# A change to a kernel

A Trainium2 kernel in Tile. Each change is traced through the code before it is run; then its result is given, and at the end why.

## The inputs

From the reference program:

~~~python
kernel_name = 'mk_xattn_seq_d4_seqx_r4_b4bd35'
~~~

The reference program's inputs, by name, type and shape:

~~~text
x: float32 [4, 512, 512]
ctx_2048: float32 [4, 512, 512]
mask_Bx1xSxS2_ff0: float32 [4, 1, 512, 512]
mask_BxS2_ik0: int32 [4, 512]
L0_xattn_Wq: float32 [512, 512]
L0_xattn_bq: float32 [512]
L0_xattn_Wk: float32 [512, 128]
L0_xattn_bk: float32 [128]
L0_xattn_Wv: float32 [512, 128]
L0_xattn_bv: float32 [128]
L0_xattn_Wo: float32 [512, 512]
L0_xattn_bo: float32 [512]
L0_xattn_gamma: float32 [512]
L0_xattn_beta: float32 [512]
L1_xattn_ln1_w: float32 [512]
L1_xattn_ln1_b: float32 [512]
L1_xattn_ln2_w: float32 [512]
L1_xattn_ln2_b: float32 [512]
L1_xattn_maa_x: float32 [512]
L1_xattn_maa_w: float32 [512]
L1_xattn_maa_k: float32 [512]
L1_xattn_maa_v: float32 [512]
L1_xattn_maa_r: float32 [512]
L1_xattn_maa_g: float32 [512]
L1_xattn_maa_w1: float32 [512, 160]
L1_xattn_maa_w2: float32 [5, 32, 512]
L1_xattn_time_decay: float32 [512]
L1_xattn_decay_w1: float32 [512, 64]
L1_xattn_decay_w2: float32 [64, 512]
L1_xattn_faaaa: float32 [32, 16, 1]
L1_xattn_Wr: float32 [512, 512]
L1_xattn_Wk: float32 [512, 512]
L1_xattn_Wv: float32 [512, 512]
L1_xattn_Wg: float32 [512, 512]
L1_xattn_Wo: float32 [512, 512]
L1_xattn_gn_w: float32 [512]
L1_xattn_gn_b: float32 [512]
L1_xattn_fmaa_k: float32 [512]
L1_xattn_fmaa_r: float32 [512]
L1_xattn_fWk: float32 [512, 512]
L1_xattn_fWr: float32 [512, 512]
L1_xattn_fWv: float32 [512, 512]
L2_xattn_ln1_w: float32 [512]
L2_xattn_ln1_b: float32 [512]
L2_xattn_ln2_w: float32 [512]
L2_xattn_ln2_b: float32 [512]
L2_xattn_maa_x: float32 [512]
L2_xattn_maa_w1: float32 [512, 160]
L2_xattn_maa_w2: float32 [5, 32, 512]
L2_xattn_maa_stack: float32 [5, 512]
L2_xattn_time_decay: float32 [512]
L2_xattn_decay_w1: float32 [512, 64]
L2_xattn_decay_w2: float32 [64, 512]
L2_xattn_faaaa: float32 [32, 16]
L2_xattn_Wr: float32 [512, 512]
L2_xattn_Wk: float32 [512, 512]
L2_xattn_Wv: float32 [512, 512]
L2_xattn_Wg: float32 [512, 512]
L2_xattn_Wo: float32 [512, 512]
L2_xattn_gn_w: float32 [512]
L2_xattn_gn_b: float32 [512]
L2_xattn_ffn_maa_k: float32 [512]
L2_xattn_ffn_maa_r: float32 [512]
L2_xattn_ffn_Wk: float32 [512, 512]
L2_xattn_ffn_Wr: float32 [512, 512]
L2_xattn_ffn_Wv: float32 [512, 512]
L3_xattn_q_w: float32 [512, 512]
L3_xattn_q_b: float32 [512]
L3_xattn_kv_w: float32 [512, 1024]
L3_xattn_kv_b: float32 [1024]
L3_xattn_out_w: float32 [512, 512]
L3_xattn_out_b: float32 [512]
L3_xattn_postnorm_w: float32 [512]
L3_xattn_mlp_w1: float32 [512, 2048]
L3_xattn_mlp_b1: float32 [2048]
L3_xattn_mlp_w2: float32 [2048, 512]
L3_xattn_mlp_b2: float32 [512]
~~~

## The kernel

This version passes the check below. Parts that the changes do not touch are left out, as marked.

~~~python
from contextlib import ExitStack
import concourse.bass as bass
import concourse.tile as tile
from concourse import mybir
from concourse._compat import with_exitstack
from concourse.masks import make_identity
F32 = mybir.dt.float32
I32 = mybir.dt.int32
AF = mybir.ActivationFunctionType
ALU = mybir.AluOpType
AX = mybir.AxisListType
PSUM = bass.MemoryType.PSUM
P = 128
B, L, C = 4, 512, 512
KC = C // P
LT = L // P
HS = 16
TS = 256
BUFS = {"mix": 4, "cx": 3}
NW = 4
NVEC = 15
(V_MAAX, V_MAA, V_DECAY, V_LN1W, V_LN1B, V_GNW, V_GNB, V_LN2W, V_LN2B, V_FK, V_FR) = (
# ... lines 23 to 25 left out
def tile_xattn_rwkv_perceiver(ctx: ExitStack, tc: tile.TileContext, t: dict, out: bass.AP):
    nc = tc.nc
    const = ctx.enter_context(tc.tile_pool(name="const", bufs=1))
    xpool = ctx.enter_context(tc.tile_pool(name="xres", bufs=1))
    wpool = ctx.enter_context(tc.tile_pool(name="w", bufs=NW))
    ident = const.tile([P, P], F32, name="ident")
    make_identity(nc, ident)
    mhalf = const.tile([P, TS // 4], F32, name="mhalf")
    nc.gpsimd.memset(mhalf, -0.5)
    def group_mask(n, name):
        g = P // n
        m = const.tile([P, n], F32, name=name)
        nc.gpsimd.memset(m, 1.0)
        nc.gpsimd.affine_select(
            out=m, in_=m, compare_op=ALU.is_ge, fill=0.0, base=0, pattern=[[-g, n]], channel_multiplier=1
        )
        nc.gpsimd.affine_select(
            out=m, in_=m, compare_op=ALU.is_ge, fill=0.0, base=g - 1, pattern=[[g, n]], channel_multiplier=-1
        )
        return m
    mask16 = group_mask(8, "mask16")
    xn = [[xpool.tile([P, C], F32, name=f"x_{b}_{lt}") for lt in range(LT)] for b in range(B)]
    def load_w(src, name):
        w = wpool.tile([P, KC, C], F32, tag="w", name=name)
        nc.sync.dma_start(w, src.rearrange("(k p) n -> p k n", p=P))
        return w
    def row_bcast(pool, src, n, name):
        r = pool.tile([P, n], F32, name=name)
        nc.sync.dma_start(r, src[None, :].to_broadcast([P, n]))
        return r
    def mm(ps, pairs):
        for i, (lhsT, rhs) in enumerate(pairs):
            nc.tensor.matmul(ps, lhsT, rhs, start=(i == 0), stop=(i == len(pairs) - 1))
    def inv_sqrt(pool, var, n, scale, eps, tag):
        r = pool.tile([P, n], F32, tag=tag, name=tag)
        nc.vector.tensor_scalar(r, var, scale, eps, ALU.mult, ALU.add)
        nc.gpsimd.tensor_tensor(r, r, mhalf[:, :n], ALU.pow)
        return r
    def layer_norm(pool, tiles, eps, dst):
        n = len(tiles)
        mv = pool.tile([P, n, 2], F32, tag="ln_mv", name="ln_mv")
        for i, x in enumerate(tiles):
            st = pool.tile([P, 6], F32, tag="ln_st", name="ln_st", bufs=2)
            nc.vector.bn_stats(st, x)
            nc.vector.bn_aggr(mv[:, i, :], st)
        rstd = inv_sqrt(pool, mv[:, :, 1], n, 1.0, eps, "ln_rs")
        for i, x in enumerate(tiles):
            nc.vector.tensor_scalar(dst[i], x, mv[:, i, 0:1], rstd[:, i : i + 1], ALU.subtract, ALU.mult)
    psum = {}
    def psum_tile(shape, name):
        pool, tag = psum["p"]
        return pool.tile(shape, F32, tag=tag, name=name)
    def layer0(ahead, ep):
        NG, NKV, HD = 4, 8, 16
        NR = 4
        with (
            tc.tile_pool(name="l0c", bufs=1) as cp,
            tc.tile_pool(name="l0b", bufs=2) as bp,
            tc.tile_pool(name="l0s", bufs=2) as sp,
            tc.tile_pool(name="l0ps", bufs=7, space=PSUM) as ps_s,
            tc.tile_pool(name="l0po", bufs=1, space=PSUM) as ps_o,
        ):
            wk = cp.tile([P, KC, P], F32, name="wk")
            nc.sync.dma_start(wk, t["L0_Wk"].rearrange("(k p) n -> p k n", p=P))
            bk = cp.tile([P, 1], F32, name="bk")
            nc.sync.dma_start(bk, t["L0_bk"][:, None])
            bq = cp.tile([P, NG], F32, name="bq")
# ... lines 93 to 95 left out
            pm2 = cp.tile([P, 2], F32, name="pm2")
            nc.vector.tensor_reduce(pm2, par, AX.X, ALU.add)
            bkm = cp.tile([P, 2], F32, name="bkm")
            nc.vector.tensor_scalar(bkm, pm2, bk, None, ALU.mult)
            one2 = cp.tile([P, 2], F32, name="one2")
# ... lines 101 to 105 left out
            mxs = cp.tile([P, 2, LT, P], F32, name="mxs")
            nc.gpsimd.memset(mxs, 0.0)
            st = {}
            FIRST, PIECE, TURN, SUMS, LAST = range(5)
            def halves(ps, pairs):
                for i, (lhsT, rhs) in enumerate(pairs):
                    if i == len(pairs) // 2:
                        yield 1, PIECE
                    nc.tensor.matmul(ps, lhsT, rhs, start=(i == 0), stop=(i == len(pairs) - 1))
            def loads(b):
                nonlocal wq, wv, bv
                d = st[b] = {"q": [None] * NG, "nm": [None] * LT, "nmT": [None] * LT, "o2": None}
                cT = d["cT"] = wpool.tile([P, KC, L], F32, tag="w", name="cT")
# ... lines 119 to 122 left out
                xT = d["xT"] = wpool.tile([P, KC, L], F32, tag="w", name="xT")
                nc.sync.dma_start(xT, t["xT"][:, b * L : (b + 1) * L].rearrange("(k p) n -> p k n", p=P))
                if wv is None:
                    wv = cp.tile([P, KC, P], F32, name="wv")
# ... lines 127 to 129 left out
            def mask(b, lt):
                nm = st[b]["nm"][lt] = bp.tile([P, L], F32, tag="nm", name="nm", bufs=5)
                nc.sync.dma_start(nm, t["mask0"][b, 0, lt * P : (lt + 1) * P, :])
            def residual(b):
                nonlocal wo, bo, gamma, beta
                if wo is None:
                    wo = load_w(t["L0_Wo"], "l0_wo")
                    bo = row_bcast(cp, t["L0_bo"], C, "bo")
                    gamma = row_bcast(cp, t["L0_gamma"], C, "gamma")
                    beta = row_bcast(cp, t["L0_beta"], C, "beta")
                for lt in range(LT):
                    nc.sync.dma_start(xn[b][lt], t["x"][b, lt * P : (lt + 1) * P, :])
                st[b]["rows"] = bo, gamma, beta
            def rows_again(b):
                rows = wpool.tile([P, KC, C], F32, tag="w", name="rows")
                for i, n in enumerate(("bo", "gamma", "beta")):
                    nc.sync.dma_start(rows[:, i], t["L0_" + n][None, :].to_broadcast([P, C]))
                st[b]["rows"] = rows[:, 0], rows[:, 1], rows[:, 2]
                st[b]["o3"] = sp.tile([P, LT, KC, P], F32, tag="aT", name="o3s", bufs=5)
            def keys(b):
                d = st[b]
                km = d["km"] = bp.tile([P, 2, L], F32, tag="km", name="km")
                pk = ps_s.tile([P, L], F32, tag="s", name="pk")
                yield from halves(pk, [(wk[:, k, :], d["cT"][:, k, :]) for k in range(KC)])
                for a in range(2):
                    nc.scalar.activation(
                        km[:, a, :], pk, AF.Identity, bias=bkm[:, a : a + 1], scale=pm2[:, a : a + 1]
                    )
            def vals(b):
                d = st[b]
                vp = d["vp"] = bp.tile([P, LT, NKV, 2 * HD], F32, tag="vp", name="vp")
                nc.gpsimd.memset(vp, 0.0)
                nc.gpsimd.memset(vp[:, :, :, HD : HD + 1], 1.0)
                pv = ps_s.tile([P, LT, NKV, HD], F32, tag="s", name="pv")
                for s in range(LT):
# ... lines 165 to 174 left out
            def query(b, g):
                d = st[b]
                q = d["q"][g] = bp.tile([P, L], F32, tag="q", name="q", bufs=3)
                pq = ps_s.tile([P, L], F32, tag="s", name="pq")
                yield from halves(pq, [(wq[:, k, g * P : (g + 1) * P], d["xT"][:, k, :]) for k in range(KC)])
                nc.scalar.activation(q, pq, AF.Identity, bias=bq[:, g : g + 1], scale=0.25)
            def maskT(b, s):
                d = st[b]
                pt = ps_s.tile([P, L], F32, tag="s", name="ptm")
                for lt in range(LT):
                    nc.tensor.transpose(pt[:, lt * P : (lt + 1) * P], d["nm"][lt][:, s * P : (s + 1) * P], ident)
                nmT = d["nmT"][s] = bp.tile([P, L], F32, tag="nmT", name="nmT", bufs=5)
                nc.scalar.copy(nmT, pt)
            def scores(u):
# ... lines 189 to 191 left out
                for r in range(NR):
                    rs = slice(32 * r, 32 * r + 32)
                    psc = ps_s.tile([P, L], F32, tag="s", name="psc")
                    nc.tensor.matmul(
                        psc,
                        d["q"][g][rs, lt * P : (lt + 1) * P],
                        d["km"][rs, a, :],
                        start=True,
                        stop=True,
                        tile_position=(32 * r, 0),
                    )
                    ps.append(psc)
                for r in range(NR):
                    sc = sp.tile([P, L], F32, tag="sc", name="sc", bufs=1)
                    c = 32 * r + HD * (1 - a)
                    nc.vector.tensor_tensor_reduce(
                        sc, ps[r], d["nm"][lt], 1.0, -3.0e38, ALU.add, ALU.max, mxs[:, a, lt, c : c + 1]
                    )
            def lowered(u):
                b, g, a, _ = u
                d = st[b]
                pt = ps_s.tile([P, LT, P], F32, tag="s", name="pmx")
                for lt in range(LT):
                    nc.tensor.transpose(pt[:, lt, :], mxs[:, a, lt, :], ident)
                q2 = d["q2", a] = sp.tile([P, L], F32, tag="q2", name="q2")
                nc.vector.tensor_tensor(q2, d["q"][g], pt.rearrange("p l q -> p (l q)"), ALU.subtract)
            def turned(u, s, aT):
                b, g, a, _ = u
                d = st[b]
                w = sp.tile([P, NR, L], F32, tag="aT", name="aT", bufs=5)
                aT.append(w)
                nmT = d["nmT"][s]
                n = NR if u == units[-1] else 1
                for r in range(NR):
                    rs = slice(32 * r, 32 * r + 32)
                    pst = ps_s.tile([P, L], F32, tag="s", name="pst")
                    nc.tensor.matmul(
                        pst,
                        d["km"][rs, a, s * P : (s + 1) * P],
                        d["q2", a][rs, :],
                        start=True,
                        stop=True,
                        tile_position=(32 * r, 0),
                    )
                    if r < n:
                        nc.vector.tensor_tensor(w[:, r, :], pst, nmT, ALU.add)
                    else:
                        nc.scalar.copy(w[:, r, :], pst)
                if n < NR:
                    nc.gpsimd.tensor_tensor(
                        w[:, n:, :], w[:, n:, :], nmT[:, None, :].to_broadcast([P, NR - n, L]), ALU.add
                    )
            def weights(s, aT):
                w = aT[s].rearrange("p r l -> p (r l)")
                nc.scalar.activation(w, w, AF.Exp)
            def values(u, aT, po, s):
                b, g, a, _ = u
                for r in range(NR):
                    nc.tensor.matmul(
                        po[32 * r : 32 * r + 32, :],
                        st[b]["vp"][:, s, 2 * r + a, :],
                        aT[s][:, r, :],
                        start=(s == 0),
                        stop=(s == LT - 1),
                        tile_position=(0, 32 * r),
                    )
            def outputs(u, po):
                b, g, a, _ = u
                d = st[b]
                o1 = sp.tile([P, L], F32, tag="o1", name="o1")
                nc.scalar.copy(o1, po)
                yield 1, PIECE
                pn = ps_s.tile([P, LT, NR, 2 * HD], F32, tag="s", name="pn")
                for lt in range(LT):
                    nc.tensor.transpose(
                        pn[:, lt].rearrange("p r d -> p (r d)"), o1[:, lt * P : (lt + 1) * P], ident
                    )
                yield 0, LAST
                if d["o2"] is None:
                    d["o2"] = [
                        sp.tile([P, NR, 2, NG, HD], F32, tag="o2", name="o2", bufs=2 * LT) for _ in range(LT)
                    ]
                rs = sp.tile([P, LT, NR], F32, tag="rs", name="rs")
                nc.vector.reciprocal(rs, pn[:, :, :, HD])
                for lt in range(LT):
                    nc.vector.tensor_tensor(
                        d["o2"][lt][:, :, a, g, :],
                        pn[:, lt, :, :HD],
                        rs[:, lt, :, None].to_broadcast([P, NR, HD]),
                        ALU.mult,
                    )
            def finish(b, lt):
                x = xn[b][lt]
                bo, gamma, beta = st[b]["rows"]
                final = b + 1 == B
                nc.gpsimd.tensor_tensor(x, x, bo, ALU.add)
                o2 = st[b]["o2"][lt].rearrange("p r a g d -> p (r a g d)")
                pt = ps_s.tile([P, KC, P], F32, tag="s", name="pt2")
                for k in range(KC):
                    nc.tensor.transpose(pt[:, k, :], o2[:, k * P : (k + 1) * P], ident)
                y = st[b]["o3"][:, lt] if final else sp.tile([P, KC, P], F32, tag="o1", name="o3")
                nc.scalar.copy(y, pt)
                yield (1 + lt if final else 2), PIECE
                pp = ps_s.tile([P, C], F32, tag="s", name="pp")
                pairs = [(y[:, k, :], wo[:, k, :]) for k in range(KC)]
                if final:
                    mm(pp, pairs)
                else:
                    yield from halves(pp, pairs)
                yield 0, LAST
                nc.vector.tensor_tensor(x, pp, x, ALU.add)
                if not final:
                    yield 1, LAST
                mv = ep.tile([P, 2, 2], F32, tag="mv_mix", name="ln_mv")[:, 0]
                s6 = ep.tile([P, 6], F32, tag="ln_st", name="ln_st", bufs=4)
                nc.vector.bn_stats(s6, x)
                nc.vector.bn_aggr(mv, s6)
                rstd = inv_sqrt(ep, mv[:, 1:2], 1, 1.0, 1e-6, "rs_mix")
                yield 1, LAST
                nc.vector.tensor_scalar(x, x, mv[:, 0:1], rstd, ALU.subtract, ALU.mult)
                nc.gpsimd.tensor_tensor(x, x, gamma, ALU.mult)
                nc.gpsimd.tensor_tensor(x, x, beta, ALU.add)
            units = [(b, g, a, lt) for b in range(B) for g in range(NG) for a in range(2) for lt in range(LT)]
            NU = len(units) // B
            todo = {}
            def later(i, ph, f, *args):
                todo.setdefault((i, ph), []).append(lambda: f(*args))
            def spread(i, gen):
                at = next(gen, None)
                if at:
                    later(i + at[0], at[1], spread, i + at[0], gen)
            def piece(i, f, *args):
                later(i, PIECE, lambda: spread(i, f(*args)))
            def values_of(u, aT, s, box):
                if s == 0:
                    box.append(ps_o.tile([P, L], F32, tag="o", name="po"))
                values(u, aT, box[0], s)
            def outputs_of(i, u, box):
                spread(i, outputs(u, box[0]))
            for b in range(B):
                o = b * NU
                ld = loads(b)
                if b == 0:
                    for _ in ld:
                        pass
                    for lt in range(LT):
                        mask(b, lt)
                    for gen in (keys(b), query(b, 0)):
                        for _ in gen:
                            pass
                    piece(0, vals, b)
                    for s in range(LT):
                        later(1 + s, PIECE, maskT, b, s)
                else:
                    later(o - 29, LAST, next, ld)
                    later(o - 16, LAST, next, ld)
                    piece(o - 14, keys, b)
                    piece(o - 10, vals, b)
                    piece(o - 4, query, b, 0)
                    for s in range(LT):
                        later(o - 4 + s, LAST, mask, b, s)
                        later(o + 2 + s, PIECE, maskT, b, s)
                later(o + 2, LAST, residual, b)
                for g in range(1, NG):
                    piece(o + (2, 6, 14)[g - 1], query, b, g)
                for lt in range(LT):
                    n = o + NU + (10 + LT * lt if b + 1 < B else 11)
                    piece(n, finish, b, lt)
            later((B - 1) * NU + 27, LAST, rows_again, B - 1)
            psum["p"] = ps_s, "s"
            next(ahead)
            later(NU + 2, LAST, next, ahead)
            for n in range(6):
                later((B - 1) * NU + (17, 18, 19, 20, 22, 24)[n], PIECE if n in (2, 5) else LAST, next, ahead)
            for i in range(len(units) + 20):
                if i < len(units):
                    u = units[i]
                    scores(u)
                    if u[3] == LT - 1:
# ... lines 371 to 381 left out
    def recurrent(lp, ep):
        NI = 4
        NT = TS // P
        units = [(li, b, hf) for li in (1, 2) for b in range(B) for hf in range(L // TS)]
        orders = {1: "wkvrg", 2: "kwvrg"}
        G = 2 * NI
        TP = TS // 2
        EARLY, SOON, MID, LATE = range(4)
        mp = sp = pvr = pyp = W = A = None
        k32 = group_mask(32, "k32")
        ksel = lp.tile([P, 4, 32], F32, name="ksel")
        nc.vector.tensor_copy(ksel, k32[:, None, :].to_broadcast([P, 4, 32]))
        kself = ksel.rearrange("p a h -> p (a h)")
        g32 = lp.tile([P, 32], F32, name="g32")
        nc.vector.tensor_reduce(g32, ident.rearrange("p (a h) -> p h a", a=4), AX.X, ALU.add)
        gm32 = lp.tile([P, 32], F32, name="gm32")
        nc.vector.tensor_scalar(gm32, g32, 1.0 / HS, None, ALU.mult)
        vsel = lp.tile([P, 32, 4], F32, name="vsel")
        nc.vector.tensor_copy(vsel, g32[:, :, None].to_broadcast([P, 32, 4]))
        vself = vsel.rearrange("p h a -> p (h a)")
        gsel = lp.tile([P, 4, 32], F32, name="gsel")
        nc.vector.tensor_copy(gsel, g32[:, None, :].to_broadcast([P, 4, 32]))
        gself = gsel.rearrange("p a h -> p (a h)")
        gmean = lp.tile([P, P], F32, name="gmean")
        nc.vector.tensor_scalar(gmean, gself, 1.0 / HS, None, ALU.mult)
        rp = lp.tile([P, TS], F32, name="rp")
        nc.gpsimd.memset(rp, 0.0)
        stT = lp.tile([P, KC, B, 2], F32, name="stT")
        nc.sync.dma_start(stT, t["stT"].rearrange("(k p) b r -> p k b r", p=P))
        yield
        small = {}
        def load_small(li):
            n = f"L{li}_"
            d = small[li] = {}
            vec = d["vec"] = lp.tile([P, KC, NVEC], F32, tag="vec", name=n + "vec", bufs=2)
            nc.sync.dma_start(vec, t[n + "vec"].rearrange("(k p) v -> p k v", p=P))
            vk = d["vk"] = lp.tile([P, NI, NVEC], F32, tag="veck", name=n + "veck", bufs=2)
            nc.sync.dma_start(vk, t[n + "vec"].rearrange("(p i) v -> p i v", i=NI))
            u = d["u"] = lp.tile([P, NI], F32, tag="u", name=n + "u", bufs=2)
            nc.sync.dma_start(u, t[n + "u"].rearrange("h (a i) -> (h a) i", i=NI))
            vp = lp.tile([P, NI, NVEC], F32, tag="vecp", name=n + "vecp", bufs=1)
# ... lines 423 to 426 left out
            gn = d["gn"] = lp.tile([P, NI, 2], F32, tag="gnv", name=n + "gn", bufs=2)
            nc.vector.tensor_scalar(gn, vp[:, :, V_GNW : V_GNB + 1], 0.5, None, ALU.mult)
            w1 = d["w1"] = lp.tile([P, KC, 160], F32, tag="w1", name=n + "w1")
            nc.sync.dma_start(w1, t[n + "maa_w1"].rearrange("(k p) n -> p k n", p=P))
            w2 = d["w2"] = lp.tile([P, C], F32, tag="w2", name=n + "w2")
            nc.sync.dma_start(w2, t[n + "maa_w2"][0:4].rearrange("f d c -> (f d) c"))
            dw1 = d["dw1"] = lp.tile([P, KC, 64], F32, tag="dw1", name=n + "dw1")
            nc.sync.dma_start(dw1, t[n + "decay_w1"].rearrange("(k p) n -> p k n", p=P))
            dw2 = d["dw2"] = lp.tile([96, C], F32, tag="dw2", name=n + "dw2")
# ... lines 436 to 439 left out
        def perm(w, i):
            return w.rearrange("p (m i) -> p i m", i=NI)[:, i]
        def flat(a):
            return a.rearrange("p a l -> p (a l)")
        def pairs(a):
            return a.rearrange("p i (m o) -> p i o m", o=2)
        def firsts(a):
            return a[:, :, :TP]
        def seconds(a):
            return a[:, :, TP:]
        def stats(tag, tiles):
            mv = ep.tile([P, NT, 2], F32, tag="mv_" + tag, name="ln_mv")
            for i, x in enumerate(tiles):
                s6 = ep.tile([P, 6], F32, tag="ln_st", name="ln_st", bufs=4)
                nc.vector.bn_stats(s6, x)
                nc.vector.bn_aggr(mv[:, i, :], s6)
            nm = mv[:, :, 0]
            nc.vector.tensor_scalar(nm, nm, -1.0, None, ALU.mult)
            rstd = inv_sqrt(ep, mv[:, :, 1], NT, 1.0, 1e-5, "rs_" + tag)
            nc.gpsimd.tensor_tensor(nm, nm, rstd, ALU.mult)
            return nm, rstd
        def scaled(tag, tiles, nm, rstd):
            if mp:
                z = mp.tile([P, NT, C], F32, tag=tag, name="z", bufs=BUFS[tag])
            else:
                z = wpool.tile([P, 2, NT, C], F32, tag="w", name="z0")[:, 0]
            for i, x in enumerate(tiles):
                nc.scalar.activation(
                    z[:, i], x, AF.Identity, bias=nm[:, i : i + 1], scale=rstd[:, i : i + 1]
                )
            return z
        def turned(z, vec, xa, wi, bi):
            for k in range(0, KC, 2):
                pt = psum_tile([P, 2, NT, P], "ptn")
                for a in range(2):
                    for i in range(NT):
                        nc.tensor.transpose(pt[:, a, i, :], z[:, i, (k + a) * P : (k + a + 1) * P], ident)
                for a in range(2):
                    nc.scalar.activation(
                        xa[:, k + a],
                        pt[:, a].rearrange("p i l -> p (i l)"),
                        AF.Identity,
                        bias=vec[:, k + a, bi : bi + 1],
                        scale=vec[:, k + a, wi : wi + 1],
                    )
        def added(dst, src):
            nc.gpsimd.dma_start(dst, src, accum_op=ALU.add)
        def shift(sx, cur, before):
            nc.gpsimd.tensor_tensor(sx[:, :, 1:], cur[:, :, : TS - 1], cur[:, :, 1:], ALU.subtract)
            nc.gpsimd.tensor_tensor(sx[:, :, 0], before, cur[:, :, 0], ALU.subtract)
        st = {}
        def mixes(q):
            li, b, hf = units[q]
            n = f"L{li}_"
            if li not in small:
# ... lines 495 to 499 left out
            cur = lp.tile([P, KC, TS], F32, tag="xa", name="xa")
# ... lines 501 to 506 left out
            last = d["last"] = ep.tile([P, KC], F32, tag="last", name="last")
            nc.scalar.copy(last, cur[:, :, TS - 1])
            yield -11 if q == 1 else -9, MID
            if mp:
                sx = mp.tile([P, KC, TS], F32, tag="sx", name="sx", bufs=1)
            else:
                both = wpool.tile([P, 2, KC, TS], F32, tag="w", name="sx0")
# ... lines 514 to 516 left out
            if mp:
                mix = mp.tile([P, KC, TS], F32, tag="mix", name="mixx", bufs=BUFS["mix"])
# ... lines 519 to 523 left out
            th = lp.tile([P, 2, TS], F32, tag="th", name="th")
# ... lines 525 to 539 left out
            def second(pair):
                for x in pair:
                    ms[x] = mp.tile([P, KC, TS], F32, tag="mix", name="mix_" + x, bufs=BUFS["mix"])
                for k in range(0, KC, 2):
                    pms = {x: psum_tile([P, 2, TS], "pmm") for x in pair}
                    for a in range(2):
                        for x in pair:
                            f = order.index(x)
                            r, w = (32 * f, c["w2"]) if f < 4 else (64, c["dw2"])
                            nc.tensor.matmul(
                                pms[x][:, a, :],
                                w[r : r + 32, (k + a) * P : (k + a + 1) * P],
                                th[r : r + 32, f // 4, :],
                                start=True,
                                stop=True,
                                tile_position=(r, 0),
                            )
# ... lines 557 to 562 left out
            def mixed(pair):
                for x in pair:
                    nc.vector.tensor_tensor(ms[x], ms[x], sx, ALU.mult)
                    if q:
                        added(ms[x], cur)
                    else:
                        nc.vector.tensor_tensor(ms[x], ms[x], cur, ALU.add)
            def product(x):
                dst = d[x] = mp.tile(full, F32, tag="o_" + x, name="o_" + x, bufs=1 if x == "v" else 2)
# ... lines 572 to 604 left out
            def gated():
                for dst, pm in gates:
                    nc.vector.scalar_tensor_tensor(dst, dst, 1.0, pm, ALU.add, ALU.mult)
# ... lines 608 to 614 left out
            if hf == 0:
                S = d["S"] = sp.tile([P, NI, HS], F32, tag="S", name="S")
# ... lines 617 to 622 left out
            td = sp.tile([64, TS], F32, tag="td", name="td", bufs=1)
# ... lines 624 to 626 left out
            w = d["w"] = mp.tile(full, F32, tag="o_w", name="o_w", bufs=1)
# ... lines 628 to 646 left out
            else:
                ruk = mp.tile(full, F32, tag="mix", name="ruk", bufs=BUFS["mix"])
# ... lines 649 to 652 left out
            if q > 0:
                ruk = mp.tile(full, F32, tag="mix", name="ruk", bufs=BUFS["mix"])
# ... lines 655 to 659 left out
            k, r = d["k"], d["r"]
            nc.gpsimd.tensor_tensor(ruk, ruk, k, ALU.mult)
            rk = mp.tile([P, NI, TP], F32, tag="rk", name="rk", bufs=1)
            nc.vector.tensor_tensor(rk, seconds(r), firsts(k), ALU.mult)
            D = d["D"] = mp.tile([P, NI, TP], F32, tag="D", name="D", bufs=1)
# ... lines 665 to 677 left out
            al = sp.tile([P, TS], F32, tag="al", name="al", bufs=1)
# ... lines 679 to 684 left out
            y = d["y"] = mp.tile(full, F32, tag="y", name="y")
            nc.gpsimd.tensor_tensor(y, d["v"], al[:, None, :].to_broadcast(full), ALU.mult)
            nc.gpsimd.tensor_tensor(seconds(y), seconds(y), rk, ALU.add)
            if q == 0:
                product("g")
# ... lines 690 to 692 left out
        def repeated(q, e):
            vr = vrs[q, e] = pvr.tile([P, 4, 2, TS], F32, tag="vr", name="vr")
            v = st[q]["v"]
            for a in range(4):
                rs = slice(32 * a, 32 * a + 32)
                nc.tensor.matmul(
                    vr[:, a].rearrange("p f l -> p (f l)"),
                    vself[rs],
                    flat(v[rs, 2 * e : 2 * e + 2, :]),
                    start=True,
                    stop=True,
                    tile_position=(32 * a, 0),
                )
        kvs, ys = {}, {}
        def begun(g):
            q, e, i = place(g)
            d = st[q]
            if units[q][2]:
                d["S"] = st[q - 1]["S"]
            kv = kvs[g] = mp.tile([P, 8, TP + 1], F32, tag="kv", name="kv")
# ... lines 713 to 725 left out
        def place(g):
            q, j = divmod(g, G)
            return q, j // NI, j % NI
        def quarters(kv):
            return kv.rearrange("p (q f) l -> p q f l", f=2)
        def states(q):
            return st[q]["S"].rearrange("p i (q e f) -> p i e q f", e=2, f=2)
        def scan(g):
            q, e, i = place(g)
            d = st[q]
            kv = kvs.pop(g)
            nc.vector.tensor_tensor_scan(flat(kv), flat(W[g % 2]), flat(kv), 0.0, ALU.mult, ALU.add)
            if units[q][2] == 0:
                nc.vector.tensor_copy(states(q)[:, i, e], quarters(kv)[:, :, :, TP])
            for h in range(2):
                y = ys[g, h] = mp.tile([P, 4, 2, TP], F32, tag="ry", name="ry", bufs=4)
# ... lines 742 to 747 left out
        def summed(g):
            q, e, i = place(g)
            d = st[q]
            if i == 0:
                d["py"] = pyp.tile([P, 2, TS], F32, tag="y", name="py")
# ... lines 753 to 762 left out
        def taken(g):
            q, e, i = place(g)
            ye = st[q]["y"][:, 2 * e : 2 * e + 2, :]
            nc.vector.tensor_tensor(ye, st[q]["py"], ye, ALU.add)
        def outputs(q):
            li, b, hf = units[q]
            n = f"L{li}_"
            c, d = small[li], st[q]
            y = d["y"]
            NQ = TS // 4
# ... lines 773 to 775 left out
            mean = sp.tile([P, TS], F32, tag="mean", name="mean", bufs=1)
# ... lines 777 to 780 left out
            sq = mp.tile(full, F32, tag="cx", name="sq", bufs=BUFS["cx"])
# ... lines 782 to 795 left out
            rstd = sp.tile([P, NQ], F32, tag="gn_rs", name="gn_rs")
            nc.vector.tensor_scalar(rstd, var, 1.0, 1e-5, ALU.mult, ALU.add)
            yield 11, EARLY
            nc.gpsimd.tensor_tensor(rstd, rstd, mhalf[:, :NQ], ALU.pow)
            yield 12, LATE
            for a in range(4):
                rs = slice(32 * a, 32 * a + 32)
                nc.scalar.copy(rp[rs, NQ * a : NQ * a + NQ], rstd[rs])
            yield 13, EARLY
            pm = psum_tile([P, TS], "pbc")
            mm(pm, [(gself, rp)])
            bc = sp.tile([P, TS], F32, tag="mean", name="bc", bufs=1)
# ... lines 808 to 811 left out
            yg = mp.tile(full, F32, tag="cx", name="yg", bufs=BUFS["cx"])
            for i in range(NI):
# ... lines 814 to 819 left out
                )
            nc.gpsimd.tensor_tensor(yg, yg, d["g"], ALU.mult)
            yield 15, MID
            wo = wpool.tile([P, NI, C], F32, tag="w", name=n + "wo")
# ... lines 824 to 836 left out
        def channels(q):
            li, b, hf = units[q]
            n = f"L{li}_"
            vec, d = small[li]["vec"], st[q]
# ... lines 841 to 845 left out
            cur = mp.tile([P, KC, TS], F32, tag="xc", name="xc", bufs=1)
            turned(z, vec, cur, V_LN2W, V_LN2B)
            last = d["lastc"] = sp.tile([P, KC], F32, tag="lastc", name="lastc")
            nc.scalar.copy(last, cur[:, :, TS - 1])
            yield 22, MID
            sx = mp.tile([P, KC, TS], F32, tag="sxc", name="sxc", bufs=1)
            shift(sx, cur, stT[:, :, b, 0] if hf == 0 else st[q - 1]["lastc"])
            def shifted(name, i):
                dst = mp.tile([P, KC, TS], F32, tag="cx", name=name, bufs=BUFS["cx"])
                for k in range(KC):
                    nc.scalar.activation(dst[:, k], sx[:, k], AF.Copy, scale=vec[:, k, i : i + 1])
                added(dst, cur)
                return dst
            yield 23, EARLY
            xk = shifted("xk", V_FK)
# ... lines 861 to 863 left out
            kk = mp.tile([P, KC, TS], F32, tag="cx", name="kk", bufs=BUFS["cx"])
# ... lines 865 to 900 left out
        def follow(q, at, gen):
            g, ph = at
            steps.setdefault((G * q + g, ph), []).append((q, gen))
        follow(0, at, first)
        for q in range(len(units)):
            if q > 0:
                follow(q, (-13 if q == 1 else -11, LATE), mixes(q))
            follow(q, (9, EARLY), outputs(q))
            follow(q, (19, LATE), channels(q))
        end = G * len(units)
        with (
            tc.tile_pool(name="rm", bufs=2) as mp,
            tc.tile_pool(name="rs", bufs=2) as sp,
            tc.tile_pool(name="rpv", bufs=1, space=PSUM) as pvr,
            tc.tile_pool(name="rpy", bufs=1, space=PSUM) as pyp,
            tc.tile_pool(name="rpp", bufs=3, space=PSUM) as pp,
        ):
            psum["p"] = pp, "p"
            W = [mp.tile([P, 8, TP + 1], F32, tag=f"W{i}", name=f"W{i}", bufs=1) for i in range(2)]
            A = mp.tile([P, 8, TP + 1], F32, tag="A", name="A", bufs=1)
            for z in (*W, A):
                nc.gpsimd.memset(z[:, :, 0:1], 0.0)
            for g in range(at[0], end + 28):
                if 0 < g <= end:
# ... lines 925 to 927 left out
                if 0 <= g < end:
                    scan(g)
                if 0 < g < end - 2 and g % NI == NI - 2:
                    repeated(*place(g + 2)[:2])
                for ph in (EARLY, SOON, MID, LATE):
                    for q, gen in steps.pop((g, ph), ()):
                        at = next(gen, None)
                        if at:
                            follow(q, at, gen)
                    if ph == MID and 0 < g <= end and g % NI == 0:
                        taken(g - 1)
    def layer3():
        NH, HD, N = 16, 32, 2 * L
        NB = N // P
        NR = 4
        T2 = 2 * P
        with (
            tc.tile_pool(name="l3c", bufs=1) as cp,
            tc.tile_pool(name="l3b", bufs=1) as bp,
            tc.tile_pool(name="l3s", bufs=2) as sp,
            tc.tile_pool(name="l3ps", bufs=7, space=PSUM) as ps_s,
            tc.tile_pool(name="l3po", bufs=1, space=PSUM) as ps_o,
        ):
            cols = cp.tile([P, KC, 3], F32, name="cols3")
# ... lines 952 to 954 left out
            ones = cp.tile([P, 32], F32, name="ones")
            nc.gpsimd.memset(ones, 1.0)
            zeros = cp.tile([P, L], F32, name="zeros")
            nc.gpsimd.memset(zeros, 0.0)
            ob = row_bcast(cp, t["L3_ob"], C, "ob")
            b1 = cp.tile([P, 4 * KC], F32, name="b1")
# ... lines 961 to 963 left out
            def begin(b):
                d = st[b]
                cT = d["cT"] = bp.tile([P, KC, L], F32, tag="cT", name="cT")
                nc.sync.dma_start(cT, t["ctxT"][:, b * L : (b + 1) * L].rearrange("(k p) n -> p k n", p=P))
                mi = sp.tile([P, L], I32, tag="sc", name="mi")
                nc.sync.dma_start(mi, t["mask3"][b : b + 1, :].to_broadcast([P, L]))
                nm = bp.tile([P, L], F32, tag="nm", name="nm", bufs=2)
                nc.vector.tensor_scalar(nm, mi, 0.0, 1e30, ALU.is_equal, ALU.mult)
                d["nm"] = nm, zeros
                mci = bp.tile([P, LT], I32, tag="mci", name="mci", bufs=2)
                nc.sync.dma_start(mci, t["mask3"][b].rearrange("(s p) -> p s", p=P))
                mc = d["mc"] = bp.tile([P, LT], F32, tag="mc", name="mc", bufs=2)
                nc.vector.tensor_scalar(mc, mci, 0.0, -1e30, ALU.is_equal, ALU.mult)
                xT = d["xT"] = bp.tile([P, KC, L], F32, tag="xT", name="xT")
                for k in range(KC):
                    pt = ps_s.tile([P, L], F32, tag="s", name="ptx")
                    for i in range(LT):
                        nc.tensor.transpose(pt[:, i * P : (i + 1) * P], xn[b][i][:, k * P : (k + 1) * P], ident)
                    nc.scalar.copy(xT[:, k, :], pt)
                    if k % 2:
                        yield
            def prep(b, m):
                d = st[b]
                ms = slice(m * P, (m + 1) * P)
                w3 = {}
                for x in "qkv":
                    w3[x] = bp.tile([P, KC, P], F32, tag="w3" + x, name="w3" + x)
                    nc.sync.dma_start(w3[x], t["L3_W" + x][:, ms].rearrange("(k p) n -> p k n", p=P))
                q = d["q", m] = bp.tile([P, L], F32, tag="q", name="q", bufs=3)
                pm = ps_s.tile([P, L], F32, tag="s", name="pq")
                mm(pm, [(w3["q"][:, k, :], d["xT"][:, k, :]) for k in range(KC)])
                nc.scalar.activation(q, pm, AF.Identity, bias=cols[:, m, 0:1], scale=-1.0 / HD)
                yield
                kT = d["k", m] = bp.tile([P, 2, L], F32, tag="kT", name="kT", bufs=3)
                v = d["v", m] = bp.tile([P, NB, P], F32, tag="v", name="v", bufs=3)
                for a, src in enumerate((d["cT"], d["xT"])):
                    pm = ps_s.tile([P, L], F32, tag="s", name="pk")
                    mm(pm, [(w3["k"][:, k, :], src[:, k, :]) for k in range(KC)])
                    nc.scalar.activation(kT[:, a, :], pm, AF.Identity, bias=cols[:, m, 1:2])
                    yield
                    pm = ps_s.tile([P, LT, P], F32, tag="s", name="pv")
                    for j in range(LT):
                        mm(pm[:, j, :], [(src[:, k, j * P : (j + 1) * P], w3["v"][:, k, :]) for k in range(KC)])
                    nc.vector.tensor_tensor(
                        v[:, a * LT : (a + 1) * LT, :],
                        pm,
                        vb[:, None, ms].to_broadcast([P, LT, P]),
                        ALU.add,
                    )
                    yield
            def row_scores(lhsT, rhs, name):
                ps = []
                for r in range(NR):
                    rs = slice(32 * r, 32 * r + 32)
                    psc = ps_s.tile([P, L], F32, tag="s", name=name)
                    nc.tensor.matmul(psc, lhsT[rs], rhs[rs], start=True, stop=True, tile_position=(32 * r, 0))
                    ps.append(psc)
                return ps
            def least(u, lt, a):
                b, m = u
                d = st[b]
                if (lt, a) == (0, 0):
                    d["mx", m] = sp.tile([P, 2, LT, NR], F32, tag="mx", name="mx", bufs=2)
                mx = d["mx", m]
                ps = row_scores(d["q", m][:, lt * P : (lt + 1) * P], d["k", m][:, a, :], "psc")
                for r in range(NR):
                    sc = sp.tile([P, L], F32, tag="sc", name="sc", bufs=2)
                    nc.vector.tensor_tensor_reduce(
                        sc,
                        ps[r],
                        d["nm"][a],
                        1.0,
                        mx[:, 0, lt, r : r + 1] if a else 3.0e38,
                        ALU.add,
                        ALU.min,
                        mx[:, a, lt, r : r + 1],
                    )
            def spread(u):
                b, m = u
                d = st[b]
                mb = d["mb"] = sp.tile([P, NR, L], F32, tag="mb", name="mb", bufs=1)
                for r in range(NR):
                    pb = ps_s.tile([P, L], F32, tag="s", name="pb")
                    for lt in range(LT):
                        nc.tensor.transpose(
                            pb[:, lt * P : (lt + 1) * P], d["mx", m][:, 1, lt, r : r + 1].to_broadcast([P, P]), ident
                        )
                    nc.scalar.copy(mb[:, r, :], pb)
            def turned(u, s):
                b, m = u
                d = st[b]
                ps = row_scores(d["k", m][:, s // LT, s % LT * P : (s % LT + 1) * P], d["q", m], "pst")
                w = d["w", s] = sp.tile([P, NR, L], F32, tag="aT", name="aT", bufs=3)
                for r in range(NR):
                    nc.vector.tensor_tensor(w[:, r, :], ps[r], d["mb"][:, r, :], ALU.subtract)
                wf = w.rearrange("p r l -> p (r l)")
                if s < LT:
                    nc.scalar.activation(wf, wf, AF.Exp, bias=d["mc"][:, s : s + 1], scale=-1.0)
                else:
                    nc.scalar.activation(wf, wf, AF.Exp, scale=-1.0)
                if s == 1:
                    acc = d["acc"] = sp.tile([P, NR, L], F32, tag="acc", name="acc", bufs=1)
                    nc.gpsimd.tensor_tensor(acc, d["w", 0], w, ALU.add)
                elif s > 1:
                    nc.gpsimd.tensor_tensor(d["acc"], d["acc"], w, ALU.add)
            def columns(po, lhsT, rhs, **kw):
                for r in range(NR):
                    nc.tensor.matmul(
                        po[32 * r : 32 * r + 32, :], lhsT(r), rhs[:, r, :], tile_position=(0, 32 * r), **kw
                    )
            def values(u, s):
                b, m = u
                d = st[b]
                if s == 0:
                    d["po"] = ps_o.tile([P, L], F32, tag="o", name="po")
                v = d["v", m]
                columns(
                    d["po"], lambda r: v[:, s, 32 * r : 32 * r + 32], d["w", s], start=(s == 0), stop=(s == NB - 1)
                )
                if s == NB - 1:
                    if "y" not in d:
                        d["y"] = bp.tile([P, KC, L], F32, tag="y", name="y")
                    nc.scalar.copy(d["y"][:, m, :], d["po"])
            def divided(u):
                b, m = u
                d = st[b]
                pn = ps_s.tile([P, L], F32, tag="s", name="pn")
                columns(pn, lambda r: ones, d["acc"], start=True, stop=True)
                rs = sp.tile([P, L], F32, tag="sc", name="rs")
                nc.vector.reciprocal(rs, pn)
                y = d["y"][:, m, :]
                nc.vector.tensor_tensor(y, y, rs, ALU.mult)
            def finish(b):
                d = st[b]
                y = d["y"]
                wo = load_w(t["L3_Wo"], "l3_wo")
                nTs, aos = [], []
                for lt in range(LT):
                    pm = ps_s.tile([P, C], F32, tag="s", name="pout")
                    mm(pm, [(y[:, k, lt * P : (lt + 1) * P], wo[:, k, :]) for k in range(KC)])
                    x = xn[b][lt]
                    ao = sp.tile([P, C], F32, tag="ao", name="ao", bufs=4)
                    nc.vector.tensor_tensor(ao, pm, ob, ALU.add)
                    nc.vector.tensor_tensor(ao, ao, x, ALU.add)
                    sq = sp.tile([P, C], F32, tag="sc", name="sq")
                    ss = sp.tile([P, 1], F32, tag="ss", name="ss")
                    nc.scalar.activation(sq, ao, AF.Square, accum_out=ss)
                    rstd = inv_sqrt(sp, ss, 1, 1.0 / C, 1e-6, "rms")
                    nc.vector.tensor_scalar(ao, ao, rstd, None, ALU.mult)
                    nc.gpsimd.tensor_tensor(x, x, b2, ALU.add)
                    aos.append(ao)
                    yield
                for h in range(L // T2):
                    nT = bp.tile([P, KC, T2], F32, tag="nT", name="nT", bufs=2)
                    for k in range(0, KC, 2):
                        pt = ps_s.tile([P, 2, 2, P], F32, tag="s", name="ptn")
                        for e in range(2):
                            for i in range(2):
                                nc.tensor.transpose(
                                    pt[:, e, i, :], aos[2 * h + i][:, (k + e) * P : (k + e + 1) * P], ident
                                )
# ... lines 1125 to 1134 left out
                for h in range(L // T2):
                    nT = nTs[h]
                    for j in range(4):
                        m1 = load_w(t["L3_W1"][:, j * C : (j + 1) * C], f"l3_m1_{j}")
                        hT = bp.tile([P, KC, T2], F32, tag="hT", name="hT", bufs=2)
                        for m in range(0, KC, 2):
                            pm = ps_s.tile([P, 2, T2], F32, tag="s", name="ph")
                            for e in range(2):
                                mm(pm[:, e, :], [(m1[:, k, (m + e) * P : (m + e + 1) * P], nT[:, k, :]) for k in range(KC)])
                            for e in range(2):
                                i = j * KC + m + e
                                nc.scalar.activation(
                                    hT[:, m + e, :], pm[:, e, :], AF.Gelu_apprx_tanh, bias=b1[:, i : i + 1]
                                )
                            yield
                        m2 = load_w(t["L3_W2"][j * C : (j + 1) * C, :], f"l3_m2_{j}")
                        for i in range(2):
                            lt = 2 * h + i
                            pm = ps_s.tile([P, C], F32, tag="s", name="po2")
                            mm(pm, [(hT[:, k, i * P : (i + 1) * P], m2[:, k, :]) for k in range(KC)])
                            nc.vector.tensor_tensor(xn[b][lt], pm, xn[b][lt], ALU.add)
                            if j == 3:
                                nc.sync.dma_start(out[b, lt * P : (lt + 1) * P, :], xn[b][lt])
                            yield
            def chain(*gens):
                for x in gens:
                    yield from x
            def piece(*gens):
                return any(next(x, NB) is None for x in gens)
            units = [(b, m) for b in range(B) for m in range(KC)]
            for _ in chain(begin(0), prep(0, 0)):
                pass
            early = rest = iter(())
            for i in range(NB * (len(units) + 1) + 2):
                n, s = divmod(i, NB)
                u, old = [units[j] if 0 <= j < len(units) else None for j in (n, n - 1)]
                if u and s == 0:
                    for _ in early:
                        pass
                    b, m = u
                    if m + 1 < KC:
                        early = prep(b, m + 1)
                    elif b + 1 < B:
                        early = chain(begin(b + 1), prep(b + 1, 0))
                if i % (NB * KC) == NB + 2 and n // KC > 0:
                    for _ in rest:
                        pass
                    rest = finish(n // KC - 1) if n // KC < B else iter(())
                if u:
                    least(u, s // 2, s % 2)
                piece(early, rest)
                if old:
                    if s == 0:
                        spread(old)
                    if i > 2 * NB and s == 1:
                        divided(units[n - 2])
                    turned(old, s)
                elif i > 2 * NB and s == 1:
                    divided(units[n - 2])
                piece(rest)
                if i > NB:
                    w, ws = divmod(i - 1, NB)
                    if w - 1 < len(units):
                        values(units[w - 1], ws)
            for _ in rest:
                pass
            for _ in finish(B - 1):
                pass
    E = mybir.EngineType
    with (
        tc.manual_schedule(engines={E.PE, E.DVE, E.Activation, E.Pool}),
        tc.tile_pool(name="rl", bufs=1) as lp,
        tc.tile_pool(name="rt", bufs=2) as ep,
    ):
        ahead = recurrent(lp, ep)
        layer0(ahead, ep)
        for _ in ahead:
            pass
    with tc.manual_schedule(engines={E.PE}):
        layer3()
def _layout(a):
    import numpy as np
    o = {}
    x, ctx = a["x"], a["ctx_2048"]
    o["x"], o["ctx"] = x, ctx
    o["xT"] = x.reshape(B * L, C).T
    o["ctxT"] = ctx.reshape(B * L, C).T
    o["stT"] = ctx[:, :2, :].transpose(2, 0, 1)
    o["mask0"] = a["mask_Bx1xSxS2_ff0"]
    o["mask3"] = a["mask_BxS2_ik0"]
    p = "L0_xattn_"
    o["L0_Wq"] = a[p + "Wq"].reshape(C, 8, 4, 16).transpose(0, 2, 1, 3).reshape(C, C)
    o["L0_bq"] = a[p + "bq"].reshape(8, 4, 16).transpose(0, 2, 1).reshape(P, 4)
# ... lines 1228 to 1253 left out
    o["L3_b1"], o["L3_b2"] = a[p + "mlp_b1"].reshape(4 * KC, P).T, a[p + "mlp_b2"]
    return {k: np.ascontiguousarray(v) for k, v in o.items()}
def kernel(**inputs):
    import numpy as np
# ... lines 1258 to 1261 left out
    for name, a in _layout({k: np.asarray(v) for k, v in inputs.items()}).items():
        arrays[f"in_{name}"] = a
        aps[name] = nc.dram_tensor(f"in_{name}", a.shape, mybir.dt.from_np(a.dtype), kind="ExternalInput").ap()
    out = nc.dram_tensor("out", (B, L, C), F32, kind="ExternalOutput").ap()
    with tile.TileContext(nc) as tc:
        tile_xattn_rwkv_perceiver(tc, aps, out)
    r = run_bass_kernel_spmd(nc, [arrays], core_ids=[0])
    return r.results[0]["out"]
~~~

## The check

Each version is built for the chip and then run in the instruction-level simulator with its race detector on. The run must end, and the outputs must be finite and agree with the reference within bounds. A version can fail by a data race, a semaphore race, a deadlock, NaN or inf, wrong values, a read of memory that it has not written, or a refusal by the build. The simulator fills memory that was never written with NaN and refuses most reads of bytes that still belong to an earlier tile. Tile gives a tile its slot at its first write; tiles of one tag take their slots in the order in which the code first writes them, while other ready work may be reordered; a deadlock over slots is found when the kernel is built. The race detector takes semaphore waits and drains, with what follows from them, as order. Queue order serves between TensorE's matmuls and transposes, except in the row-tile case below; on another engine it does not order a compute instruction's write after an earlier compute instruction's read, whatever the distance. It also counts as data races, when nothing orders them, two engines on one PSUM bank and 32-partition quadrant, reads included; two matmuls from different row tiles of one tiling mode into one bank and quadrant; and two Pool instructions in which different Q7 cores both read or both write the same 16 partitions, the cores being counted from each operand's start partition. A wait on an engine's compute instruction covers its earlier compute instructions. Most reads of SBUF or PSUM bytes last written under another tensor's name are refused, padding included.

## Change 1, to the kernel above

~~~diff
--- before.py
+++ after.py
@@ -1062,10 +1062,10 @@
                 else:
                     nc.scalar.activation(wf, wf, AF.Exp, scale=-1.0)
                 if s == 1:
-                    acc = d["acc"] = sp.tile([P, NR, L], F32, tag="acc", name="acc", bufs=1)
+                    acc = d["acc", m] = sp.tile([P, NR, L], F32, tag="acc", name="acc", bufs=1)
                     nc.gpsimd.tensor_tensor(acc, d["w", 0], w, ALU.add)
                 elif s > 1:
-                    nc.gpsimd.tensor_tensor(d["acc"], d["acc"], w, ALU.add)
+                    nc.gpsimd.tensor_tensor(d["acc", m], d["acc", m], w, ALU.add)
             def columns(po, lhsT, rhs, **kw):
                 for r in range(NR):
                     nc.tensor.matmul(
@@ -1084,15 +1084,18 @@
                     if "y" not in d:
                         d["y"] = bp.tile([P, KC, L], F32, tag="y", name="y")
                     nc.scalar.copy(d["y"][:, m, :], d["po"])
+            def counted(u):
+                b, m = u
+                d = st[b]
+                pn = ps_s.tile([P, L], F32, tag="s", name="pn")
+                columns(pn, lambda r: ones, d["acc", m], start=True, stop=True)
+                rs = d["rs", m] = sp.tile([P, L], F32, tag="sc", name="rs")
+                nc.vector.reciprocal(rs, pn)
             def divided(u):
                 b, m = u
                 d = st[b]
-                pn = ps_s.tile([P, L], F32, tag="s", name="pn")
-                columns(pn, lambda r: ones, d["acc"], start=True, stop=True)
-                rs = sp.tile([P, L], F32, tag="sc", name="rs")
-                nc.vector.reciprocal(rs, pn)
                 y = d["y"][:, m, :]
-                nc.vector.tensor_tensor(y, y, rs, ALU.mult)
+                nc.vector.tensor_tensor(y, y, d["rs", m], ALU.mult)
             def finish(b):
                 d = st[b]
                 y = d["y"]
@@ -1162,10 +1165,13 @@
             def piece(*gens):
                 return any(next(x, NB) is None for x in gens)
             units = [(b, m) for b in range(B) for m in range(KC)]
+            NU = NB * len(units)
+            LAG = 2
             for _ in chain(begin(0), prep(0, 0)):
                 pass
             early = rest = iter(())
-            for i in range(NB * (len(units) + 1) + 2):
+            left = 0
+            for i in range(NU + NB + LAG):
                 n, s = divmod(i, NB)
                 u, old = [units[j] if 0 <= j < len(units) else None for j in (n, n - 1)]
                 if u and s == 0:
@@ -1176,26 +1182,32 @@
                         early = prep(b, m + 1)
                     elif b + 1 < B:
                         early = chain(begin(b + 1), prep(b + 1, 0))
-                if i % (NB * KC) == NB + 2 and n // KC > 0:
+                w, ws = divmod(i - NB - LAG, NB)
+                if u and ws == 0 and w and w % KC == 0:
                     for _ in rest:
                         pass
-                    rest = finish(n // KC - 1) if n // KC < B else iter(())
+                    rest = finish(w // KC - 1)
+                    left = 38
                 if u:
                     least(u, s // 2, s % 2)
-                piece(early, rest)
+                if piece(early):
+                    pass
+                elif piece(rest):
+                    left -= 1
                 if old:
                     if s == 0:
                         spread(old)
-                    if i > 2 * NB and s == 1:
-                        divided(units[n - 2])
+                if ws == NB - 1 and 0 <= w < len(units):
+                    counted(units[w])
+                if old:
                     turned(old, s)
-                elif i > 2 * NB and s == 1:
-                    divided(units[n - 2])
-                piece(rest)
-                if i > NB:
-                    w, ws = divmod(i - 1, NB)
-                    if w - 1 < len(units):
-                        values(units[w - 1], ws)
+                if left and (n < len(units) - KC or left > 2 * (NU + NB - i) - (NU - i) // 2):
+                    if piece(rest):
+                        left -= 1
+                if 0 <= w < len(units):
+                    values(units[w], ws)
+                    if ws == NB - 1:
+                        divided(units[w])
             for _ in rest:
                 pass
             for _ in finish(B - 1):
~~~

### Trace

1. Hunks, in order.
 - `turned`: the accumulator key becomes `d["acc", m]`. The tile is the same, SBUF pool `sp`, tag "acc", bufs=1.
 - `divided` is split. `counted` does the ones-matmul into a PSUM tile of tag "s" and the reciprocal into `d["rs", m]` (tag "sc", pool default of 2 slots). `divided` keeps only the multiply on `d["y"][:, m, :]`.
 - Loop head: `NU` = 8*16 = 128, `LAG = 2`, `left = 0`, range 128+8+2 = 138 trips (before: 8*17+2 = 138).
 - Loop body: `finish` now starts on `w, ws = divmod(i - NB - LAG, NB)`. `piece(early, rest)` becomes either/or, the second `piece(rest)` becomes conditional on `left`, and `values` runs two trips behind `turned` instead of one. Touched, among others: tag "aT" (bufs=3), "o" (PSUM, bufs=1), "y" (bp, bufs=1), "sc", "acc", "s".

2. Accumulator. Unit w's last add is in `turned(old, 7)` at i = 8(w+1)+7. `counted(units[w])` runs at ws=7, which is i = 10+8w+7 = 8(w+2)+1, so n = w+2 and s = 1. In that same trip `turned(old, 1)` opens the next "acc" tile, but `counted` stands before it in the code. The ones-matmul is therefore the last reader before the slot moves. For the last unit w=15, i=137 is the final trip and `old` is None; `counted` still runs, since it has its own condition. This closes.

3. Does `LAG = 2` fit three "aT" slots? At trip i, `turned` writes tile number i-8 and `values` reads tile i-10. Live at that moment are i-8, i-9 and i-10, three tiles. Tile i-11 was read by `values` at trip i-1, earlier in the code. First trips: i=8 writes tile 0, i=9 tile 1, i=10 tile 2 and reads tile 0, i=11 writes tile 3 into tile 0's slot. The GpSimd reader `d["w", 0]` at s=1 comes before that too. The key `("w", s)` is rewritten only 8 trips later, so the lookups are right. Three slots are exactly enough.

4. Does `rs` survive from `counted` to `divided`? Between them come `turned` (no "sc" tile), at most one `piece(rest)` (at most one `sq` of tag "sc") and `values`. With two slots, `rs` and `sq` sit side by side, and `least` of the next trip comes after `divided`. `rs` is written by `reciprocal` under its own name before its read. `nc.vector.tensor_tensor(y, y, d["rs", m], ALU.mult)` has two SBUF inputs on all partitions, which is legal. `divided` follows `values` in the trip with ws=7, where `nc.scalar.copy(d["y"][:, m, :], d["po"])` is written first. Nothing fails here.

5. Start of `finish`. At ws=0 and w=4, 8, 12 the trips are i = 42, 74, 106. In the trip before, `divided(units[w-1])` completed `y` for that b, so its data is ready.

6. Does `finish(b)` finish reading `y` before the next batch's `y` is opened? `d["y"] = bp.tile([P, KC, L], F32, tag="y", name="y")` is in a bufs=1 pool. Batch b+1's first write is the `scalar.copy` of unit w=4(b+1) at ws=7, seven trips after the start. The old `y` is read by `mm(pm, [(y[:, k, lt * P : ...` for lt 0 to 3, one lt per `next`, so four steps must be issued by then. For i=42 (n=5) and i=74 (n=9), `n < len(units) - KC` means n < 12 and holds. The second `piece(rest)` then runs each trip, giving at least eight steps by trips 49 and 81. Those two close.

7. The third start is i=106, n=13, so n < 12 is false and `left > 2 * (NU + NB - i) - (NU - i) // 2` decides. The first call needs `early` exhausted. At i=104, `early = prep(3, 2)`. `prep` yields once after q and twice for each of two a, five times in all, so `piece(early)` is true at i=104 to 108. At 109, 110 and 111 `next(x, NB)` returns 8, `piece` is false, and `rest` steps: lt=0, 1, 2. `left` goes 38, 37, 36, 35. At i=112 `early = prep(3, 3)`, true at 112 to 116.

8. Second call, threshold against `left`:
 - i=106: 60-11 = 49 against 38
 - 107: 48 against 38; 108: 46 against 38
 - 109: 45 against 37; 110: 43 against 36; 111: 42 against 35
 - 112: 48-8 = 40 against 35; 113: 46-7 = 39 against 35
 - 114: 44-7 = 37 against 35; 115: 42-6 = 36 against 35
 - 116: 40-6 = 34 against 35, true.

 So lt=3 of `finish(2)` is first issued at trip 116.

9. At trip 113, (w, ws) = divmod(103, 8) = (12, 7). `values(units[12], 7)` finds no "y" in batch 3's dict and opens a new one; its first write is the ScalarE copy out of unit 12's `po`. The only "y" slot still belongs to batch 2, and its release depends on every accessor, the lt=3 matmuls of trip 116 included. The copy must wait for them.

10. Can PE reach trip 116? At trip 114, (w, ws) = (13, 0), so `d["po"] = ps_o.tile([P, L], F32, tag="o", name="po")` is opened and its first matmul needs the one "o" slot. That slot is held by unit 12's `po` until the copy of step 9 has read it. `with tc.manual_schedule(engines={E.PE})` keeps PE in written order, so the `finish(2)` matmuls of trip 116 stand behind the blocked matmul of trip 114. The cycle is: copy into new `y` waits for the lt=3 matmul on old `y`; that matmul waits in PE order for unit 13's first value matmul; that one waits for the copy. Letting ScalarE reorder other work does not open it, since the copy itself has no slot. The initialiser of `st` is in an omitted line, but `if "y" not in d` and the per-b `d["xT"]` show one dict per batch.

11. Remaining places. `counted` takes one tag-"s" tile and frees it through the reciprocal. `for _ in rest` after the loop drains `finish(2)` and comes too late to matter. PSUM tiles "s" and "o" stay separate, so no bank is shared by two live tiles.

12. Weighing: the accumulator, "aT" and `rs` orders all close by code order. The "y"/"o" slot cycle at trips 113 to 116 is fixed by the written PE order and holds on every schedule. A wait over slots is found while the kernel is built, before any value is computed. The forecast is a deadlock reported at build.

Verdict before the run: it deadlocks (chance of passing: 4 in 100).

### Result

The version deadlocked.

~~~text
DeadlockException: Deadlock detected!
Tile l3_m2_1_23559 (needed by I-23560, InstDMACopy from kernel.py::50) is waiting for a slot of tag 'w' of pool 'w' (bufs=4); all of that tag's slots are held by l3_m1_0_23320, l3_m1_1_23474, l3_m2_0_23401, l3_wo_22794.
Tile y_23057 (needed by I-23058, InstTensorCopy from kernel.py::1086) is waiting for a slot of tag 'y' (without tag= or offset=, a tile's tag is its name) of pool 'l3b' (bufs=1); all of that tag's slots are held by y_21192.
Tile po_23109 (needed by I-23110, InstMatmult from kernel.py::1071) is waiting for a slot of tag 'o' of pool 'l3po' (bufs=1); all of that tag's slots are held by po_22679.
If the tiles on a line above must be live at the same time, raise bufs= for their tag or give some of them another tag.
  line 1278, in kernel: with tile.TileContext(nc) as tc:
~~~

## Trying a fix

Steps 8 to 10 found it: `y_23057` waits for `y_21192`, and `po_23109` for `po_22679`. `l3_wo_22794` likewise stays held by the late fourth matmul group, starving `l3_m2_1_23559`. The throttle `left > 2 * (NU + NB - i) - (NU - i) // 2` must exempt the first four steps.

~~~diff
--- before.py
+++ after.py
@@ -1202,5 +1202,5 @@
                 if old:
                     turned(old, s)
-                if left and (n < len(units) - KC or left > 2 * (NU + NB - i) - (NU - i) // 2):
+                if left and (n < len(units) - KC or left > 34 or left > 2 * (NU + NB - i) - (NU - i) // 2):
                     if piece(rest):
                         left -= 1
~~~

With `left` at 38, 37 and 36 the second call now runs at trips 106 to 108, and the first call issues lt=3 at 109. All readers of the old `y` then precede trip 113 and the blocked `po` at 114. No tile or byte is added; the extra `sq` tiles fall outside the `counted` to `divided` span. A fault hidden later in the altered tail is the remaining risk, judged small. Chance of passing: 90 in 100.

The patched version passed the check.

The run confirms that four early steps of `finish(2)` break the ring, at the build and not on a chip. The patch cures the fault and gives up the throttle on three of those steps, at trips 106 to 108. "must exempt the first four steps" asks too much: the first call takes three by trip 111, so by the count, which was not tried, one second-call step ahead of the first value matmul of trip 114 would do. A second "y" slot is another place, its space untried.

## Why change 1 failed

A one-slot tile's last read, where TensorE makes it, has to be issued, in TensorE's written order, ahead of any TensorE work that depends on the next tile of that tag. The rule comes from `bufs=1` for "y" and "o" together with `tc.manual_schedule(engines={E.PE})`. Before the change the second `piece(rest)` ran unconditionally in every trip, which brought all four reads of `y` out in time.

On a chip. The build stops while the instructions are being ordered, so no program exists and nothing reaches a chip.

The trace in hindsight. The forecast was right. Steps 8 to 10 decided it, and their counts recompute correctly.

Step 1 is false where it says "`piece(early, rest)` becomes either/or": the old `any(...)` already stopped at the first true result, so `rest` was stepped there only when `early` was exhausted. Nothing later depends on it.

Step 6 sets its bound a little early where it says that four steps "must be issued by then": the copy may wait, and what counts is that the fourth step stands ahead of the next unit's first value matmul, one trip later. The deadlock does not turn on this, since trip 116 is past both bounds.

Step 10 rested on the left-out line that initialises `st` and inferred one dict per batch; the wait for a new `y` settles that. The trace did not mention the "w" wait. The patched version passed with only the gate changed, which bears the count out.

To carry over. When a change paces a generator by a condition, find where its last read of a one-slot tile is issued on an engine kept in written order. That place must come before the first work on that engine that waits, directly or through other tiles, for the next tile of that tag.
